# A change to a kernel

A Trainium2 kernel in raw Bass. Each change is traced through the code before it is run; then its result is given, and at the end why.

## The inputs

The reference program's inputs, by name, type and shape:

~~~text
x: float32 [2, 512, 512]
ctx_2048: float32 [2, 1024, 512]
mask_BxS2_bk0: bool [2, 1024]
mask_BxS2_ff1: float32 [2, 1024]
L0_attn_Wq: float32 [512, 512]
L0_attn_Wk: float32 [512, 512]
L0_attn_Wv: float32 [512, 512]
L0_attn_Wo: float32 [512, 512]
L0_ffn_gate_weight: float32 [16, 512]
L0_ffn_e_score_correction_bias: float32 [16]
L0_ffn_gate_proj: float32 [16, 352, 512]
L0_ffn_up_proj: float32 [16, 352, 512]
L0_ffn_down_proj: float32 [16, 512, 352]
L0_ffn_shared_gate_w: float32 [704, 512]
L0_ffn_shared_up_w: float32 [704, 512]
L0_ffn_shared_down_w: float32 [512, 704]
L1_attn_w_in: float32 [3072, 512]
L1_attn_w_out: float32 [512, 2048]
L1_attn_rms_w: float32 [512]
L1_xattn_Wq: float32 [512, 512]
L1_xattn_bq: float32 [512]
L1_xattn_Wk: float32 [512, 512]
L1_xattn_bk: float32 [512]
L1_xattn_Wv: float32 [512, 512]
L1_xattn_bv: float32 [512]
L1_xattn_Wqf: float32 [64, 32]
L1_xattn_Wkf: float32 [64, 32]
L1_xattn_Wo: float32 [512, 512]
L1_xattn_bo: float32 [512]
L1_ffn_w_shared1: float32 [512, 352]
L1_ffn_w_shared2: float32 [352, 512]
L1_ffn_w1: float32 [8, 512, 352]
L1_ffn_w2: float32 [8, 352, 512]
L1_ffn_w_router: float32 [512, 8]
~~~

## The kernel

This version passes the check below. Parts that the changes do not touch are left out, as marked.

~~~python
from contextlib import ExitStack
import concourse.bass as bass
from concourse import mybir
F32 = mybir.dt.float32
F32R = mybir.dt.float32r
BF16 = mybir.dt.bfloat16
I32 = mybir.dt.int32
U8 = mybir.dt.uint8
ALU = mybir.AluOpType
ACT = mybir.ActivationFunctionType
AX = mybir.AxisListType
P = 128
B, T, D = 2, 512, 512
NTOK = B * T
NT = NTOK // P
TT = T // P
# ... lines 17 to 25 left out
class Signal:
    def __init__(self, sem):
        self.sem, self.value, self.by, self.planned, self.raised = sem, {}, {}, 0, {}
    def plan(self, key, by=1):
        assert key not in self.value, key
        self.planned += by
        self.value[key], self.by[key] = self.planned, by
    def after(self, *key):
        return self.sem, self.value[key]
    def up(self, *key):
        step = 16 if self.by[key] >= 16 else 1
        self.raised[key] = self.raised.get(key, 0) + step
        assert self.raised[key] <= self.by[key], key
        return self.sem, step
class Chain:
    def __init__(self, sem):
        self.sem, self.n = sem, 0
    def up(self):
        self.n += 1
        return self.sem, 1
    def now(self):
        return self.sem, self.n
class Kernel:
# ... lines 49 to 55 left out
    def event(self, name, stage=""):
# ... lines 57 to 60 left out
    def constants(self, t):
        e = self.pool
        self.ones, self.earlier = self.sb("ones", [P], BF16), self.sb("earlier", [P], BF16)
        self.upto, self.full, self.number = self.sb("upto", [16, 16]), self.sb("full", [7]), self.sb("number", [64])
# ... lines 65 to 72 left out
        e.memset(self.upto[:, :, :], 1.0).then_inc(*s_ones.up())
# ... lines 74 to 85 left out
        self.pool_registers = [self.pool.alloc_register(f"expert{i}") for i in range(5)]
# ... lines 87 to 102 left out
    def sb(self, name, shape, dt=F32, scope=None):
        return (scope or self.ctx).enter_context(self.nc.sbuf_tensor(name, [P] + list(shape), dt))
def product(pe, out, lhs, rhs, first=True, last=True, check=True):
# ... lines 106 to 118 left out
class Norm:
    def __init__(self, k, name, sb, y=None, rms=None, banks=None):
# ... lines 121 to 128 left out
        self.s_shift, self.s_x, self.s_w = k.event("shift", "n"), k.event("moved", "n"), k.event("rms", "n")
# ... lines 130 to 140 left out
    def _inverse_root(self):
# ... lines 142 to 145 left out
        e.tensor_scalar(i.bitcast(I32), i.bitcast(I32), -1.0, float(0x5F3759DF), ALU.mult, ALU.add).then_inc(*d.up())
# ... lines 147 to 188 left out
    def dve_shift(self):
# ... lines 190 to 195 left out
        e.sem_inc(*self.s_shift.up(self.name))
# ... lines 197 to 277 left out
    def pool_tile(self, i):
# ... lines 279 to 283 left out
        if i == NT - 1:
            m.then_inc(*self.s_x.up(self.name))
class Attention:
    SLOTS, SR, TR, OB = 3, 4, 3, 7
# ... lines 288 to 298 left out
        sb = lambda nm, shape, dt=F32: k.sb(f"{name}_{nm}", shape, dt, s)
# ... lines 300 to 311 left out
        self.PH, self.PL = [PHL[:, i, :] for i in range(2)], [PHL[:, 2 + i, :] for i in range(2)]
        self.top, self.total, self.inv = (sb(x, [self.SLOTS, 4]) for x in ("top", "total", "inv"))
# ... lines 314 to 358 left out
    def split(self, m):
# ... lines 360 to 365 left out
        if n in self.SPLIT:
            c, ahead = self.SPLIT[n]
            if j + ahead < self.STEPS:
                of.append((j + ahead, c))
        return of
    def plan(self):
        k, N = self.k, self.name
        sig = lambda x: k.event(x, "a")
        self.s_w = [sig("w0"), sig("w1")]
        self.s_cs = sig("cs")
        self.s_turn = [sig("turn0"), sig("turn1")]
        self.s_stack = [[sig(f"stack{s}{part}") for part in range(2)] for s in range(2)]
        self.s_proj, self.s_vt, self.s_s, self.s_tp, self.s_av, self.s_out = map(sig, (
            "proj", "vt", "s", "tp", "av", "out"))
        self.s_whi, self.s_hi, self.s_vev, self.s_vhi, self.s_ex, self.s_phi, self.s_ohi, self.s_rhi = map(
            sig, ("whi", "hi", "vev", "vhi", "ex", "phi", "ohi", "rhi"))
        self.s_lo, self.s_vlo, self.s_mx, self.s_inv, self.s_plo, self.s_x, self.s_olo, self.s_p1, self.s_p3 = map(
            sig, ("lo", "vlo", "mx", "inv", "plo", "x", "olo", "p1", "p3"))
        self.s_zero, self.s_wlo, self.s_p2, self.s_nrm = map(sig, ("zero", "wlo", "p2", "nrm"))
# ... lines 385 to 402 left out
        for m in self.loops:
# ... lines 404 to 406 left out
            for x in self.fill(m):
# ... lines 408 to 438 left out
                else:
                    self.s_out.plan((N,) + x[1:])
                    self.s_x.plan((N,) + x[1:])
# ... lines 442 to 462 left out
        up, dn = slice(0, hd), slice(hd, P)
# ... lines 464 to 471 left out
        e, N = self.k.sp, self.name
# ... lines 473 to 517 left out
    def pool(self, entry):
        e, N = self.k.pool, self.name
# ... lines 520 to 528 left out
        last = self.causal[:, T - P:T]
        e.wait_ge(*self.k.g.now())
        e.affine_select(out=last, in_=last, compare_op=ALU.is_ge, fill=MASKED, base=0, pattern=[[-1, P]],
# ... lines 532 to 557 left out
        e, N = self.k.pool, self.name
# ... lines 559 to 561 left out
    def act(self, entry):
        e, N = self.k.act, self.name
# ... lines 564 to 566 left out
        for m in self.loops:
# ... lines 568 to 575 left out
            if 0 <= m < self.M:
                sl = m % self.SLOTS
                for ci, chunk in enumerate(self.CHUNKS):
                    e.wait_ge(*self.s_mx.after(N, m, chunk[-1][0]))
                    for i, off in chunk:
                        E = self.E[sl][:, self.E_AT[i]:self.E_AT[i] + P * (i + 1)]
                        x = e.activation(E, E, ACT.Exp, scale=-1.0, bias=self.top[:, sl, i:i + 1],
# ... lines 583 to 597 left out
            if 3 <= m < self.M + 3 and self.jobs[m - 3][3] == self.heads - 1:
                j, b, r, h = self.jobs[m - 3]
                e.wait_ge(*self.s_av.after(N, m - 3))
                e.activation(self.QH[:, r, b * T:b * T + T], self.k.bank[self.OB][:, :], ACT.Copy).then_inc(
                    *self.s_ohi.up(N, j, r, b))
    def _act_rotated(self, m):
        e, N = self.k.act, self.name
# ... lines 605 to 612 left out
    def _act_weights(self, j, c):
        e, N = self.k.act, self.name
        r = self.raw_slot[j, c]
        e.wait_ge(*self.s_w[r].after(N, j, c))
        if j:
            e.wait_ge(*(self.s_out.after(N, j - 1, NT - 1) if c >= self.wt else self.s_proj.after(N, j - 1, c, B - 1)))
        e.activation(self.WH[:, c, :, :], self.raw[:, r, :, :], ACT.Copy).then_inc(*self.s_whi.up(N, j, c))
    def _act_fill(self, m):
        e, N = self.k.act, self.name
# ... lines 622 to 648 left out
    def dve(self, entry, loaded=None):
        e, N, X = self.k.dve, self.name, self.k.X
# ... lines 651 to 660 left out
        for m in self.loops:
            if m == self.M and self.rotary is None:
                e.wait_ge(*self.k.s_cleared.after())
            if 0 <= m < self.M:
                sl = m % self.SLOTS
                for ci, chunk in enumerate(self.CHUNKS):
                    bank = self.k.bank[self.score_bank[m, ci]]
                    e.wait_ge(*self.s_s.after(N, m, ci))
                    for i, off in chunk:
                        w = P * (i + 1)
                        e.tensor_tensor_reduce(self.E[sl][:, self.E_AT[i]:self.E_AT[i] + w], self.causal[:, T - w:T],
                                               bank[:, off:off + w], -1.0, HUGE, ALU.add, ALU.min,
                                               self.top[:, sl, i:i + 1]).then_inc(*self.s_mx.up(N, m, i))
# ... lines 674 to 694 left out
            if 3 <= m < self.M + 3 and self.jobs[m - 3][3] == self.heads - 1:
# ... lines 696 to 698 left out
                low_part(e, self.QL[:, r, a], self.k.bank[self.OB][:, :], self.QH[:, r, a]).then_inc(
                    *self.s_olo.up(N, j, r, b))
    def _dve_rotate(self, x):
        e, N, s = self.k.dve, self.name, self.slot[x]
# ... lines 703 to 708 left out
    def _dve_fill(self, m):
        e, N, X = self.k.dve, self.name, self.k.X
        for x in self.fill(m):
# ... lines 712 to 727 left out
            else:
                _, j, g = x
                e.wait_ge(*self.s_out.after(N, j, g))
                if j:
                    e.wait_ge(*self.s_x.after(N, j - 1, g))
                elif g == 0 and self.norm.rms is not None:
                    e.wait_ge(*self.norm.s_x.after(N))
                e.tensor_tensor(X[:, g, :], bank[:, :], X[:, g, :], ALU.add).then_inc(*self.s_x.up(N, j, g))
                if j == self.STEPS - 1:
                    e.wait_ge(*self.s_x.after(N, j, g))
                    self.k.row_stats(g)
    def pe(self, entry):
        e, N = self.k.pe, self.name
# ... lines 741 to 758 left out
    def _pe_fill(self, m, emptied):
        e, N, Q = self.k.pe, self.name, self.qtiles
        y = lambda kk, a: (self.k.YH[:, kk, a], self.k.YL[:, kk, a])
        for x in self.fill(m):
# ... lines 763 to 785 left out
            else:
# ... lines 787 to 797 left out
                emptied[bk] = self.s_x.after(N, j, g)
    def _pe_scores(self, m, emptied):
        e, N = self.k.pe, self.name
# ... lines 801 to 823 left out
        e, N, sl = self.k.pe, self.name, m % self.SLOTS
# ... lines 825 to 838 left out
    def _pe_values(self, m, emptied):
        e, N = self.k.pe, self.name
# ... lines 841 to 843 left out
        if h == 0 and self.OB in emptied:
            e.wait_ge(*emptied[self.OB])
        for ci, chunk in enumerate(self.TCHUNKS):
            e.wait_ge(*self.s_plo.after(N, m, ci))
            for sblk, _ in chunk:
                a = slice(self.P_AT[sblk], self.P_AT[sblk] + T - sblk * P)
                t = product(e, self.k.bank[self.OB][:, sblk * P:T],
                            [(self.VH[:, h, b * TT + sblk, :], self.VL[:, h, b * TT + sblk, :])],
                            [(self.PH[m % 2][:, a], self.PL[m % 2][:, a])],
                            first=h == 0 and sblk == 0, last=h == self.heads - 1 and ci == 2)
        t.then_inc(*self.s_av.up(N, m))
        if h == self.heads - 1:
            emptied[self.OB] = self.s_olo.after(N, j, r, b)
    def projections_done(self):
        return self.s_proj.after(self.name, *[x[1:] for m in self.loops for x in self.fill(m) if x[0] == "P"][-1])
    def end(self):
        self.scope.close()
        return self.s_x.after(self.name, self.STEPS - 1, NT - 1)
class Memory:
    HALF = CT // 2
    def __init__(self, k, ctxT, ctx_rows, mask):
        self.k, self.ctxT, self.rows, self.mask = k, ctxT, ctx_rows, mask
        self.scale = float(D) ** -0.5
        self.scope = s = ExitStack()
        sb = lambda nm, shape, dt=F32: k.sb(f"m_{nm}", shape, dt, s)
# ... lines 869 to 871 left out
        self.ma, self.mf = sb("ma", [B, SC], U8), sb("mf", [SC])
        self.mb, self.valid, self.ones = sb("mb", [B, SC], BF16), sb("valid", [B]), sb("ones", [P], BF16)
        self.E = [sb(f"E{i}", [SC]) for i in range(2)]
        self.PH, self.PL = [sb(f"PH{i}", [SC], F32R) for i in range(2)], [sb(f"PL{i}", [SC], F32R) for i in range(2)]
        self.top, self.total = sb("top", [NT, 2]), sb("total", [NT, 2])
        self.nb, self.inv = sb("nb", [NT]), sb("inv", [NT])
        self.norm = Norm(k, "m", lambda nm, shape: sb(f"n_{nm}", shape), banks=list(range(NT)))
        sig = lambda x: k.event(x, "m")
        self.s_mask, self.s_c0, self.s_c1, self.s_r = map(sig, ("mask", "c0", "c1", "r"))
        self.s_ones, self.s_mf, self.s_mb, self.s_clo_pool, self.s_rlo_pool = map(
            sig, ("ones", "mf", "mb", "clo_pool", "rlo_pool"))
        self.s_valid, self.s_clo_dve, self.s_rlo_dve = map(sig, ("valid", "clo_dve", "rlo"))
        self.s_chi, self.s_rhi, self.s_phi, self.s_ex = map(sig, ("chi", "rhi", "phi", "ex"))
        self.s_s, self.s_tp, self.s_out = map(sig, ("s", "tp", "out"))
        self.s_nb, self.s_plo, self.s_x = map(sig, ("nb", "plo", "x"))
        self.s_mask.plan((), 32)
        self.s_ones.plan(())
        for b in range(B):
# ... lines 890 to 901 left out
        for i in range(NT):
# ... lines 903 to 906 left out
            for s_ in (self.s_out, self.s_nb, self.s_x):
# ... lines 908 to 910 left out
    def sp(self, entry):
        e = self.k.sp
        e.wait_ge(*entry)
        for b in range(B):
            e.dma_start(self.ma[:, b, :], self.mask[b].rearrange("(a n) -> a n", a=1).broadcast_to([P, SC])).then_inc(
                *self.s_mask.up())
        for b in range(B):
# ... lines 918 to 1033 left out
    def _dve_top(self, n):
        e, d, nb = self.k.dve, self.k.d, self.nb[:, n:n + 1]
        for h in range(2):
            e.wait_ge(*self.s_s.after(n, h))
            e.tensor_reduce(self.top[:, n, h:h + 1], self.k.bank[(2 * n + h) % 4][:, :], AX.X, ALU.max).then_inc(*d.up())
        e.wait_ge(*d.now())
        e.tensor_reduce(nb, self.top[:, n, :], AX.X, ALU.max, negate=True).then_inc(*d.up())
# ... lines 1041 to 1055 left out
    def _dve_add(self, i):
# ... lines 1057 to 1059 left out
        e.scalar_tensor_tensor(out=X[:, i, :], in0=self.k.bank[6 + i % 2][:, :], scalar=self.inv[:, i:i + 1], in1=X[:, i, :],
                               op0=ALU.mult, op1=ALU.add).then_inc(*self.s_x.up(i))
        e.wait_ge(*self.s_x.after(i))
# ... lines 1063 to 1088 left out
    def _pe_out(self, i, emptied):
# ... lines 1090 to 1099 left out
        emptied[bk] = self.s_x.after(i)
# ... lines 1101 to 1111 left out
    def _pe_scores(self, i, emptied):
# ... lines 1113 to 1117 left out
        for h in range(2):
# ... lines 1119 to 1121 left out
            product(e, self.k.bank[bk][:, :], [(self.k.YH[:, kk, ts], self.k.YL[:, kk, ts]) for kk in range(KD)],
                    [(self.CH[:, kk, a], self.CL[:, kk, a]) for kk in range(KD)], last=False)
# ... lines 1124 to 1128 left out
    def end(self):
        self.scope.close()
        return self.s_x.after(NT - 1)
class Mixture:
    XB, OB, UB, DB = 3, 2, 3, 3
    def __init__(self, k, name, w_up, w_down, routed, shared, gated, router, bias, top):
        self.k, self.name, self.w_up, self.w_down = k, name, w_up, w_down
        self.R, self.shared, self.gated, self.router, self.bias, self.top = routed, shared, gated, router, bias, top
        self.NR = (top * NTOK + routed * (P - 1)) // P
        self.scope = s = ExitStack()
        sb = lambda nm, shape, dt=F32: k.sb(f"{name}_{nm}", shape, dt, s)
        self.sb = sb
        R, cols = routed, INNER * (2 if gated else 1)
# ... lines 1142 to 1149 left out
        xb, ob = sb("xb", [self.XB * D]), sb("ob", [self.OB * D])
        self.xb, self.ob = ([x[:, i * D:(i + 1) * D] for i in range(n)] for x, n in ((xb, self.XB), (ob, self.OB)))
        self.scratch, self.taken = {"early": xb, "late": ob}, {"early": 0, "late": 0}
        self.XH, self.XL = sb("XH", [KD, P], F32R), sb("XL", [KD, P], F32R)
        self.gate = sb("gate", [INNER])
        self.HH, self.HL = sb("HH", [3, P], F32R), sb("HL", [3, P], F32R)
        self.rw, self.RH, self.RL = sb("rw", [KD, R]), sb("rh", [KD, R], F32R), sb("rl", [KD, R], F32R)
        self.bs, self.sc, self.den = sb("bs", [R]), sb("sc", [NT, R]), sb("den", [NT])
# ... lines 1158 to 1164 stand in the diff
        self.first, self.last = NT, NT + self.NR - 1
        self.groups = 4 if bias is not None else 1
        self.experts = [0] + [shared + g * (R // self.groups) + x for x in range(R // self.groups)
                              for g in range(self.groups)] + list(range(1, shared))
        self.plan()
    def scratched(self, name, where, shape):
        n = 1
# ... lines 1172 to 1186 left out
    def out_bank(self, n):
        return 6 if n < self.first else 6 + n % 2
# ... lines 1189 to 1192 left out
    def plan(self):
        k, N = self.k, self.name
        sig = lambda x: k.event(x, "f")
        self.s_router, self.s_bias = sig("router"), sig("bias")
        self.s_up, self.s_down = sig("up"), sig("down")
        self.s_xin = [sig(f"x_in{i}") for i in range(self.XB)]
        self.s_kept = [sig(f"kept{i}") for i in range(self.OB)]
        self.s_uhi_act, self.s_dhi_act, self.s_rhi, self.s_prob = map(sig, ("uhi_act", "dhi_act", "rhi", "prob"))
        self.s_xhi, self.s_gate, self.s_hthi = map(sig, ("xhi", "gate", "hthi"))
# ... lines 1202 to 1208 stand in the diff
        self.s_across, self.s_turned = sig("across"), sig("turned")
        self.s_logits, self.s_pos, self.s_xt, self.s_g, self.s_u, self.s_ht, self.s_out = map(
            sig, ("logits", "pos", "xt", "g", "u", "ht", "out"))
        self.s_router.plan((N,), 16)
        if self.bias is not None:
            self.s_bias.plan((N,), 16)
        else:
            self.s_shifted.plan((N,))
        for s_ in (self.s_rhi, self.s_rlo, self.s_logits, self.s_prob, self.s_chosen, self.s_pos, self.s_place,
                   self.s_owner, self.s_ends):
            s_.plan((N,))
        for b in range(B):
# ... lines 1221 to 1224 left out
        for i in range(2):
            self.s_dhi_act.plan((N, i))
        for w in range(len(self.experts)):
            self.s_up.plan((N, w), 16)
            for s_ in (self.s_ulo, self.s_dlo) + ((self.s_uhi, self.s_dhi) if w else ()):
                s_.plan((N, w))
            self.s_down.plan((N, w), 32)
# ... lines 1232 to 1250 stand in the diff
            if kind == "routed":
                self.s_xin[i % self.XB].plan((N, i), 16)
                self.s_kept[i % self.OB].plan((N, i), 16)
                for s_ in (self.s_xt, self.s_xhi, self.s_xlo):
                    s_.plan((N, i))
        for j in range(self.top):
# ... lines 1257 to 1266 stand in the diff
    def buffer(self, w):
        return (self.s_ulo.value[self.name, w]) % self.UB
    def down_buffer(self, w):
        return (self.s_dlo.value[self.name, w]) % self.DB
    def sp(self, entry):
        e, N = self.k.sp, self.name
# ... lines 1273 to 1277 left out
        for n in range(self.first - 2, self.last + 3):
            i = n + 2 - self.first
            if i < self.NR:
                if i < self.top:
                    e.wait_ge(*self.s_sent[i].after(N))
                if i >= self.XB:
                    e.wait_ge(*self.s_xt.after(N, i - self.XB))
                e.dma_start(self.xb[i % self.XB], self.k.table[i * P:i * P + P, :]).then_inc(
                    *self.s_xin[i % self.XB].up(N, i))
            i = n - 2 - self.first
            if i >= 0:
# ... lines 1289 to 1301 stand in the diff
        self._load_up(0)
        self._load_down(0)
        e.wait_ge(*self.norm.s_y.after(N, NT - 1))
        for kk in range(KD):
            e.wait_ge(*self.s_uhi_act.after(N, kk))
            m = low_part(e, self.UL[:, self.buffer(0), kk, :], self.uraw[:, kk, :], self.UH[:, self.buffer(0), kk, :])
        m.then_inc(*self.s_ulo.up(N, 0))
# ... lines 1309 to 1312 left out
        m.then_inc(*self.s_dlo.up(N, 0))
# ... lines 1314 to 1317 left out
        for j in range(self.top):
# ... lines 1319 to 1321 left out
            for i in range(NT):
                e.indirect_dma_start(out=self.k.table[0:self.NR * P, :],
                                     out_offset=bass.IndirectOffsetOnAxis(ap=self.idx[:, j, i:i + 1], axis=0),
                                     in_=self.rows[i], in_offset=None).then_inc(*self.s_sent[j].up(N))
# ... lines 1326 to 1328 left out
        e.wait_ge(*self.s_ends.after(N))
        for w in range(4, W + 1):
            if (w - 4) % 4 == 0:
                n = min(4, W + 1 - w)
                regs = self.k.pool_registers[0:n]
                self._load_bounded(e, self.k.pool_loaded[0:n], regs, self.ends[0:1, w - 4:w - 4 + n])
            e.wait_ge(self.s_out.sem, regs[(w - 4) % 4])
            e.sem_inc(*self.s_passed.up(N, w))
# ... lines 1337 to 1370 stand in the diff
            e.reg_alu(reg, x, 1, ALU.max)
    def _pool_add(self, j, i):
        e, X, row, g = self.k.pool, self.k.X, self.back[j % 2][i], self.k.g
        e.wait_ge(*self.s_got[j % 2][i].after(self.name, j))
        e.tensor_scalar(row, row, self.wj[:, j, i:i + 1], 0.0, ALU.mult, ALU.add).then_inc(*g.up())
        e.wait_ge(*g.now())
        if j:
            e.wait_ge(*self.added[j - 1, i])
        e.tensor_tensor(X[:, i, :], X[:, i, :], row, ALU.add).then_inc(*g.up())
        self.added[j, i] = g.now()
    def _gather(self, j, i):
        self.k.pool.indirect_dma_start(
            out=self.back[j % 2][i], out_offset=None, in_=self.k.table[0:self.NR * P, :],
            in_offset=bass.IndirectOffsetOnAxis(ap=self.idx[:, j, i:i + 1], axis=0)).then_inc(
            *self.s_got[j % 2][i].up(self.name, j))
    def halves(self):
        return (slice(0, P), slice(0, 2)), (slice(0, 96), slice(2, 3))
    def _load_up(self, w):
        e, N = self.k.pool, self.name
        if w:
            e.wait_ge(*self.s_ulo.after(N, w - 1))
        e.dma_start(self.uraw[:, :, :], self.w_up[self.experts[w]]).then_inc(*self.s_up.up(N, w))
# ... lines 1393 to 1395 left out
    def _load_down(self, w):
        e, N, x = self.k.pool, self.name, self.experts[w]
        if w:
            e.wait_ge(*self.s_dlo.after(N, w - 1))
# ... lines 1400 to 1402 left out
    def _up(self, w):
        e, N, b = self.k.pool, self.name, self.buffer(w)
# ... lines 1405 to 1407 left out
        low_part(e, self.UL[:, b, :, :], self.uraw[:, :, :], self.UH[:, b, :, :]).then_inc(*self.s_ulo.up(N, w))
        if w + 1 < len(self.experts):
            self._load_up(w + 1)
    def _down(self, w):
        e, N, b = self.k.pool, self.name, self.down_buffer(w)
# ... lines 1413 to 1419 left out
        m.then_inc(*self.s_dlo.up(N, w))
        if w + 1 < len(self.experts):
            self._load_down(w + 1)
    def act(self, entry):
        e, N, bank = self.k.act, self.name, self.k.bank
# ... lines 1425 to 1435 left out
        for n in range(len(self.steps)):
            if n == self.first:
# ... lines 1438 to 1442 left out
            if self.first <= n < self.last:
                self._act_rows(n + 1 - self.first)
# ... lines 1445 to 1451 left out
        e, N = self.k.act, self.name
        e.wait_ge(*self.s_across.after(N, b))
        e.activation(self.ob[b][0:self.R, :], self.k.bank[4 + b][0:self.R, :], ACT.Copy).then_inc(*self.s_turned.up(N, b))
    def _act_rows(self, i):
        e, N = self.k.act, self.name
        e.wait_ge(*self.s_xt.after(N, i))
        if i >= 1:
            e.wait_ge(*(self.s_u if self.gated else self.s_g).after(N, self.first + i - 1))
# ... lines 1460 to 1462 left out
        e, N, b, db = self.k.act, self.name, self.buffer(0), self.down_buffer(0)
# ... lines 1464 to 1477 left out
    def dve(self, entry):
        e, N, X, bank = self.k.dve, self.name, self.k.X, self.k.bank
# ... lines 1480 to 1485 left out
        adds, done = self.adds, 0
# ... lines 1487 to 1489 left out
        for n in range(len(self.steps) + 1):
            if n == self.first:
                self._evict(n - 1)
                self._dve_rows(0)
            if n < len(self.steps) and self.gated:
# ... lines 1495 to 1500 left out
            if self.first <= n < self.last:
                self._dve_rows(n + 1 - self.first)
            if n >= 1 and n != self.first:
                self._evict(n - 1)
            if n < len(self.steps):
                e.wait_ge(*self.s_hthi.after(N, n))
                for ps, cs, src in self._transposed():
                    m = low_part(e, self.HL[ps, cs, :], src, self.HH[ps, cs, :])
                m.then_inc(*self.s_htlo.up(N, n))
            if n < NT:
                self._some(routing, 200 if n == NT - 1 else 10 if self.gated else 7)
# ... lines 1512 to 1520 stand in the diff
        for _ in range(n):
            next(steps, None)
    def _dve_rows(self, i):
        e, N = self.k.dve, self.name
        e.wait_ge(*self.s_xhi.after(N, i))
        low_part(e, self.XL[:, :, :], self.k.bank[0][:, :].rearrange("p (c t) -> p c t", c=KD),
                 self.XH[:, :, :]).then_inc(*self.s_xlo.up(N, i))
    def _evict(self, n):
        e, N, X = self.k.dve, self.name, self.k.X
        kind, x, i = self.steps[n]
        e.wait_ge(*self.s_out.after(N, n))
        if kind == "shared":
            if i in self.x_last:
                e.wait_ge(*self.x_last[i])
            e.tensor_tensor(X[:, i, :], self.k.bank[self.out_bank(n)][:, :], X[:, i, :], ALU.add).then_inc(*self.s_ev.up(N, n))
            self.x_last[i] = self.s_ev.after(N, n)
        else:
            if i >= self.OB:
                e.wait_ge(*self.s_kept[i % self.OB].after(N, i - self.OB))
            e.tensor_copy(self.ob[i % self.OB], self.k.bank[self.out_bank(n)][:, :]).then_inc(*self.s_ev.up(N, n))
    def _add(self, j, i):
        e, N, X = self.k.dve, self.name, self.k.X
        e.wait_ge(*self.s_got[j % 2][i].after(N, j))
        e.wait_ge(*self.x_last[i])
        e.scalar_tensor_tensor(out=X[:, i, :], in0=self.back[j % 2][i], scalar=self.wj[:, j, i:i + 1], in1=X[:, i, :],
                               op0=ALU.mult, op1=ALU.add).then_inc(*self.s_x.up(N, j, i))
        self.x_last[i] = self.s_x.after(N, j, i)
        if j == self.top - 1 and self.bias is not None:
            e.wait_ge(*self.x_last[i])
            self.k.row_stats(i)
    def _ranks(self, v, same, before, ge, top):
# ... lines 1552 to 1567 left out
        e.tensor_scalar(before, before, 0.5 - top, None, ALU.is_ge).then_inc(*d.up())
# ... lines 1569 to 1574 left out
    def _largest(self, v, above):
        e, d, R, top = self.k.dve, self.k.d, self.R, self.top
        best, nth, both = self.banked(0, 384, [NT, 8]), self.banked(7, 256, [NT, R]), self.banked(7, 384, [NT, R])
        of, equal = self.scratched("of", "early", [NT]), self.scratched("equal", "early", [NT, R])
# ... lines 1579 to 1583 left out
        least = best[:, :, top - 1:top].broadcast_to([P, NT, R])
# ... lines 1585 to 1598 left out
        e.scalar_tensor_tensor(out=both, in0=nth, scalar=float(top), in1=equal, op0=ALU.is_le,
# ... lines 1600 to 1604 left out
    def _route(self):
        e, d, N, R = self.k.dve, self.k.d, self.name, self.R
        early = lambda name, shape: self.scratched(name, "early", shape)
# ... lines 1608 to 1610 left out
        self.go, chosen = self.banked(7, P, [NT, R]), early("chosen", [NT, R])
# ... lines 1612 to 1617 left out
        kept = self.taken["early"]
        if self.bias is not None:
# ... lines 1620 to 1622 left out
            ch, pair, gs = early("ch", [NT, R]), early("pair", [NT * G, 6]), early("gs", [NT, G])
            gt, before = early("gt", [NT * G, S_]), self.banked(0, 320, [NT, G])
            ge = [early(f"ge{i}", [NT, G]) for i in range(2)]
# ... lines 1626 to 1652 left out
        else:
            factor = 1.0
            mx = early("mx", [NT])
# ... lines 1656 to 1672 left out
        C, self.taken["early"] = chosen, kept
# ... lines 1674 to 1683 left out
        order = late("order", [NT, R])
        e.wait_ge(*d.now())
        e.tensor_tensor(order, nth, mine, ALU.mult).then_inc(*d.up())
        yield
        more, tiles, below = early("more", [R, 7]), self.banked(0, 480, [R]), early("below", [R, R])
        end, before, place = late("end", [R]), early("before", [R]), late("place", [NT, R])
# ... lines 1690 to 1700 left out
        e.scalar_tensor_tensor(out=below, in0=tiles.rearrange("p (a r) -> p a r", a=1).broadcast_to([P, R, R]),
                               scalar=1.0, in1=self.k.upto[:, 0:R, 0:R], op0=ALU.add, op1=ALU.mult).then_inc(*d.up())
        yield
        e.wait_ge(*d.now())
        e.tensor_reduce(end, below, AX.X, ALU.add).then_inc(*d.up())
        yield
        e.wait_ge(*d.now())
        e.scalar_tensor_tensor(out=before, in0=end, scalar=1.0, in1=tiles, op0=ALU.subtract,
# ... lines 1709 to 1711 left out
        e.scalar_tensor_tensor(out=place, in0=before.rearrange("p (a r) -> p a r", a=1).broadcast_to([P, NT, R]),
                               scalar=float(P), in1=self.k.bank[0][:, 0:NT * R].rearrange("p (t r) -> p t r", r=R),
# ... lines 1714 to 1716 left out
        one, spot = [ones[:, 0:NT, :], ones[:, NT:, :]], late("spot", [self.top, NT])
        e.wait_ge(*self.s_place.after(N))
        for j in range(self.top):
            if j >= 2:
                e.wait_ge(*self.s_idx.after(N, j - 2))
            e.scalar_tensor_tensor(out=one[j % 2], in0=order, scalar=float(j + 1), in1=place,
# ... lines 1723 to 1730 left out
        yield from self._tables(end, ones, late("count", [self.NR]))
# ... lines 1732 to 1750 left out
        for j in range(self.top):
            e.wait_ge(*d.now())
            e.scalar_tensor_tensor(out=one[j % 2], in0=order, scalar=float(j + 1), in1=share,
# ... lines 1754 to 1756 left out
            e.tensor_reduce(self.wj[:, j, :], one[j % 2], AX.X, ALU.add).then_inc(*d.up())
            yield
        e.wait_ge(*d.now())
    def _tables(self, end, ones, count):
        e, d, N, R, NR = self.k.dve, self.k.d, self.name, self.R, self.NR
        past = ones[:, :, :].rearrange("p n r -> p (n r)").bitcast(BF16).rearrange("p (n r) -> p n r", r=R)
        e.tensor_scalar(self.ends[0:1, 0:R], end[0:1, :], float(self.s_out.value[N, NT - 1]), None, ALU.add).then_inc(
# ... lines 1764 to 1771 stand in the diff
            if a:
                e.wait_ge(*d.now())
            e.tensor_tensor(past[0:1, 0:n, :], self.k.number[0:1, a:a + n].rearrange("p (s a) -> p s a", a=1).broadcast_to([1, n, R]),
                            end[0:1, :].rearrange("p (a r) -> p a r", a=1).broadcast_to([1, n, R]), ALU.is_ge).then_inc(*d.up())
            yield
            e.wait_ge(*d.now())
            e.tensor_reduce(count[0:1, a:a + n], past[0:1, 0:n, :], AX.X, ALU.add).then_inc(*d.up())
            yield
        e.wait_ge(*d.now())
        e.tensor_scalar(self.owner[0:1, 0:NR], count[0:1, 0:NR], float(R - 1), float(self.s_ulo.value[N, 1]), ALU.min,
                        ALU.add).then_inc(*self.s_owner.up(N))
        yield
    def pe(self, entry):
        e, N, bank = self.k.pe, self.name, self.k.bank
        e.wait_ge(*entry)
        self.norm.pe(self._pe_logits)
        for b in range(B):
            self._pe_turn_logits(b)
        emptied = {i: self.norm.s_lo.after(N, NT - 4 + i) for i in range(4)}
        emptied.update({4 + b: self.s_turned.after(N, b) for b in range(B)})
        emptied[7] = self.s_place.after(N)
        at = {}
        for n in range(len(self.steps) + 1):
            if n == self.first:
                self._pe_down(n - 1, at, emptied)
                self._pe_rows(0, emptied)
            if n < len(self.steps):
# ... lines 1799 to 1801 left out
            if self.first <= n < self.last:
                self._pe_rows(n + 1 - self.first, emptied)
            if n >= 1 and n != self.first:
                self._pe_down(n - 1, at, emptied)
            if n < len(self.steps):
# ... lines 1807 to 1813 left out
        e, N = self.k.pe, self.name
# ... lines 1815 to 1822 left out
        e, N, R = self.k.pe, self.name, self.R
# ... lines 1824 to 1831 left out
    def _pe_turn_logits(self, b):
        e, N, R = self.k.pe, self.name, self.R
# ... lines 1834 to 1837 left out
        if b == B - 1:
            m.then_inc(*self.s_logits.up(N))
    def _pe_places(self, emptied):
        e, N, R = self.k.pe, self.name, self.R
# ... lines 1842 to 1851 left out
    def _weights_at(self, n, at):
        e, N = self.k.pe, self.name
        kind, x, i = self.steps[n]
        if kind == "shared":
            w = 0 if x == 0 else len(self.experts) - 1
            if i == 0:
                e.wait_ge(*self.s_ulo.after(N, w))
# ... lines 1859 to 1863 left out
        if i % 8 == 0:
            m = min(8, self.NR - i)
            self._load_bounded(e, self.k.pe_loaded[0:m], self.k.pe_registers[i // 8 % 2][0:m], self.owner[0:1, i:i + m])
        reg = self.k.pe_registers[i // 8 % 2][i % 8]
        v = e.snap(reg, min_val=1, max_val=64)
        e.wait_ge(self.s_ulo.sem, reg)
        at[n] = (reg, bass.ds(v % self.UB, 1), bass.ds(v % self.DB, 1))
    def _pe_up(self, n, at, emptied):
        e, N, bank = self.k.pe, self.name, self.k.bank
        kind, x, i = self.steps[n]
        self._weights_at(n, at)
        buf = at[n][1]
        if kind == "shared":
# ... lines 1877 to 1882 left out
        for x, done in ((0, self.s_g), (1, self.s_u)) if self.gated else ((0, self.s_g),):
# ... lines 1884 to 1886 left out
            product(e, bank[bk][:, 0:INNER], lhs, [(flat(self.UH[:, buf, kk, a]), flat(self.UL[:, buf, kk, a]))
                                                   for kk in range(KD)]).then_inc(*done.up(N, n))
            emptied[bk] = (self.s_hid if x else self.s_gate).after(N, n)
    def _pe_down(self, n, at, emptied):
        e, N, bk = self.k.pe, self.name, self.out_bank(n)
        kind, x, i = self.steps[n]
        reg, _, buf = at[n]
        if reg is None:
            if i == 0:
                e.wait_ge(*self.s_dlo.after(N, 0 if x == 0 else len(self.experts) - 1))
        else:
            e.wait_ge(self.s_dlo.sem, reg)
# ... lines 1899 to 1906 left out
        emptied[bk] = self.s_ev.after(N, n)
    def done(self, i):
        return self.s_x.after(self.name, self.top - 1, i)
    def end(self):
        self.scope.close()
        return self.s_x.after(self.name, self.top - 1, NT - 1)
class Linear:
# ... lines 1914 to 1916 left out
    def __init__(self, k, t, free):
# ... lines 1918 to 1920 left out
        sb = lambda nm, shape, dt=F32: k.sb(f"lin_{nm}", shape, dt, s)
# ... lines 1922 to 1925 left out
        self.W = {"k": (W1H, W1L), "v": (W2H, W2L), "q": (W1H, W1L), "o": (W2H, W2L)}
# ... lines 1927 to 1939 left out
        self.acc = sb("acc", [B * NP, 2 * VA])
        self.zerob = sb("zerob", [3 * 4 * VA], BF16)
        self.kvH, self.kvL = sb("kvH", [B * NP, 2 * VA], F32R), sb("kvL", [B * NP, 2 * VA], F32R)
# ... lines 1943 to 1950 left out
        sig = lambda x: k.event(x, "l")
        self.s_w, self.s_small, self.s_fr, self.s_ctx, self.s_am, self.s_bo = map(
            sig, ("w", "small", "fr", "ctx", "am", "bo"))
        self.s_frz, self.s_zero, self.s_flo, self.s_wlo_pool, self.s_clo_pool = map(
            sig, ("frz", "zero", "flo", "wlo", "clo_pool"))
        self.s_whi, self.s_fhi, self.s_chi, self.s_khi, self.s_vhi, self.s_kfhi = map(
            sig, ("whi", "fhi", "chi", "hi", "vhi", "kfhi"))
        self.s_kvhi, self.s_qhi, self.s_qfhi, self.s_ohi = map(sig, ("kvhi", "qhi", "qfhi", "ohi"))
        self.s_wlo_dve, self.s_clo_dve, self.s_klo, self.s_v, self.s_kf, self.s_vlo, self.s_kflo = map(
            sig, ("wlo_dve", "clo_dve", "lo", "v", "kf", "vlo", "kflo"))
        self.s_acc, self.s_kvlo, self.s_qlo, self.s_qflo, self.s_o, self.s_olo, self.s_x = map(
            sig, ("acc", "kvlo", "qlo", "qflo", "o", "olo", "x"))
        self.s_k, self.s_vp, self.s_f, self.s_c, self.s_sum = map(sig, ("proj", "vt", "av", "xt", "ht"))
        self.s_q, self.s_qf, self.s_read, self.s_ot, self.s_out = map(sig, ("g", "u", "s", "ot", "out"))
# ... lines 1965 to 1976 left out
        for b in range(B):
# ... lines 1978 to 1998 left out
        for b in range(B):
# ... lines 2000 to 2005 left out
            for i in range(TT):
# ... lines 2007 to 2009 left out
                for s_ in (self.s_ot, self.s_ohi, self.s_olo, self.s_out, self.s_x):
# ... lines 2011 to 2015 left out
    def weights(self, x, kk, a):
        return self.W[x][0][:, kk, a], self.W[x][1][:, kk, a]
# ... lines 2018 to 2028 left out
    def sp(self, entry):
# ... lines 2030 to 2044 left out
        for b in range(B):
# ... lines 2046 to 2062 left out
        for event, which in ((self.s_clo_pool, self.pools(b, h)), (self.s_clo_dve, range(KD))):
# ... lines 2064 to 2066 left out
    def pool(self, entry):
# ... lines 2068 to 2080 left out
        for b in range(B):
# ... lines 2082 to 2101 left out
    def act(self, entry):
# ... lines 2103 to 2108 left out
        for b in range(B):
            if b:
                self._context_high(b, 0, range(KD))
            for i in range(CT):
                if i == 2:
                    self._context_high(b, 1, range(KD))
                if b == B - 1 and i == CT - 2:
# ... lines 2116 to 2134 left out
        e.wait_ge(*self.s_c.after(B - 1, CT - 1))
        for b in range(B):
# ... lines 2137 to 2159 left out
    def _sums_high(self):
        e = self.k.act
        e.wait_ge(*self.s_acc.after(B - 1, 7))
# ... lines 2163 to 2165 left out
    def _weights_high(self, x, which):
        e = self.k.act
        e.wait_ge(*self.s_w.after(x))
        for kk in which:
            e.activation(self.W[x][0][:, kk, :], self.raws(x)[:, kk, :], ACT.Copy).then_inc(*self.s_whi.up(x, kk))
# ... lines 2171 to 2183 left out
    def dve(self, entry):
# ... lines 2185 to 2192 left out
        for b in range(B):
# ... lines 2194 to 2196 left out
            for i in range(CT):
# ... lines 2198 to 2203 left out
                if b == B - 1 and i == CT - 1:
# ... lines 2205 to 2222 left out
        for b in range(B):
# ... lines 2224 to 2238 left out
            for i in range(TT + 2):
# ... lines 2240 to 2245 left out
                if i >= 2:
                    x = X[:, b * TT + i - 2, :]
                    e.wait_ge(*self.s_out.after(b, i - 2))
                    e.tensor_tensor(x, bank[2 + i % 2][:, :], x, ALU.add).then_inc(*self.s_x.up(b, i - 2))
                    e.wait_ge(*self.s_x.after(b, i - 2))
# ... lines 2251 to 2259 left out
        before = (b, i - 1) if i else (b - 1, CT - 1)
# ... lines 2261 to 2294 left out
    def pe(self, entry):
# ... lines 2296 to 2298 left out
        for b in range(B):
# ... lines 2300 to 2314 left out
        for b in range(B):
# ... lines 2316 to 2327 left out
    def _pe_keys(self, b, h, emptied):
# ... lines 2329 to 2333 left out
        for c in range(KD):
            if c in emptied:
                e.wait_ge(*emptied[c])
            for kk in range(KD):
                if b == 0 and h == 0 and c == 0:
                    e.wait_ge(*self.s_clo_dve.after(0, 0, kk))
                m = product(e, self.k.bank[c][:, :], [self.weights("k", kk, slice(c * P, c * P + P))],
                            [(self.CH[:, kk, hs], self.CL[:, kk, hs])], first=kk == 0, last=kk == KD - 1)
# ... lines 2342 to 2428 left out
    def _pe_project(self, b, i, emptied):
# ... lines 2430 to 2437 left out
        emptied[r] = self.s_x.after(b, i)
    def end(self):
        self.scope.close()
        return self.s_x.after(B - 1, TT - 1)
def program(nc, t):
    with ExitStack() as ctx:
# ... lines 2444 to 2448 left out
        s_zero, s_ident, s_identb, s_end = (k.event(x) for x in ("zeroed", "ident", "identb", "stored"))
# ... lines 2450 to 2467 left out
        k.ahead = ExitStack()
        k.context_ahead(t["ctxT"])
        entry = None
        stages = (
                lambda: Attention(k, "a0", t["a0_qkv"], t["a0_wo"], heads=4, qtiles=1, hd=32),
                lambda: Memory(k, t["ctxT"], t["ctx"], t["mem_mask"]),
                lambda: Mixture(k, "f0", t["f0_up"], t["f0_down"], routed=16, shared=2, gated=True,
                                router=t["f0_router"], bias=t["f0_bias"], top=6),
                lambda: Attention(k, "a1", t["a1_qkv"], t["a1_wo"], heads=2, qtiles=4, hd=64, rotary=t["rotary"],
                                  rms=t["rms_w"]),
                lambda: Linear(k, t, stage.projections_done()),
                lambda: Mixture(k, "f1", t["f1_up"], t["f1_down"], routed=8, shared=1, gated=False,
                                router=t["f1_router"], bias=None, top=2))
        for make in stages:
            stage = make()
            stage.sp(entry)
            stage.pool(entry)
            stage.act(entry)
            if entry is None:
                stage.dve(entry, loaded)
            else:
                stage.dve(entry)
            stage.pe(entry)
# ... lines 2491 to 2497 stand in the diff
        k.sp.wait_ge(*s_end.after())
_OUT = [((B, T, D), "float32")]
def _laid_out(i):
    import numpy as np
    c = np.ascontiguousarray
    def by_rows(w):
        return w.reshape(KD, P, -1).transpose(1, 0, 2)
    def qkv(wq, wk, wv):
        steps = np.stack([np.concatenate([by_rows(x) for x in parts], axis=2) for parts in zip(wq, wk, wv)])
        return c(steps.reshape(4, P, KD, -1, P).transpose(0, 1, 3, 2, 4))
# ... lines 2508 to 2510 left out
    a["ctxT"] = c(ctx.transpose(0, 2, 1).reshape(B, KD, P, SC).transpose(0, 2, 1, 3))
    a["ctx"] = c(ctx.reshape(B, CT, P, D).transpose(0, 2, 1, 3))
# ... lines 2513 to 2530 left out
    up = np.stack(two(i["L0_ffn_shared_up_w"]) + list(i["L0_ffn_up_proj"]))
# ... lines 2532 to 2548 left out
    a["l_mask"] = i["mask_BxS2_ff1"].reshape(B, CT, P).transpose(0, 2, 1)
# ... lines 2550 to 2562 left out
~~~

## The check

Each version is built for the chip and then run in the instruction-level simulator with its race detector on. The run must end, and the outputs must be finite and agree with the reference within bounds. A version can fail by a data race, a semaphore race, a deadlock, NaN or inf, wrong values, a read of memory that it has not written, or a refusal by the build. The simulator fills memory that was never written with NaN and refuses most reads of bytes that still belong to an earlier tile.

## Change 1, to the kernel above

~~~diff
--- before.py
+++ after.py
@@ -1158,7 +1158,7 @@
         self.chosen = sb("chosen", [NT + 1, R], BF16)
         self.idx = sb("idx", [top, NT], mybir.dt.uint32)
         self.wj = sb("wj", [top, NT])
-        self.owner, self.ends = sb("owner", [64], mybir.dt.int32), sb("ends", [R + 2], mybir.dt.int32)
+        self.owner, self.ends = sb("owner", [64], mybir.dt.int32), sb("ends", [R + top], mybir.dt.int32)
         self.norm = Norm(k, name, lambda nm, shape: sb(f"n_{nm}", shape), self.rows)
         self.steps = [("shared", 0, i) for i in range(NT)] + [("routed", None, i) for i in range(self.NR)] + [
             ("shared", x, i) for x in range(1, shared) for i in range(NT)]
@@ -1202,7 +1202,7 @@
         self.s_uhi, self.s_ulo, self.s_dhi, self.s_dlo = map(sig, ("uhi", "ulo", "dhi", "dlo"))
         self.s_sent = [sig(f"sent{j}") for j in range(6)]
         self.s_got = [[sig(f"got{x}_{i}") for i in range(NT)] for x in range(2)]
-        self.s_passed = sig("passed")
+        self.s_passed, self.s_stored = sig("passed"), sig("stored")
         self.s_rlo, self.s_shifted, self.s_chosen, self.s_place, self.s_idx, self.s_owner, self.s_ends = map(
             sig, ("rlo", "shifted", "chosen", "place", "idx", "owner", "ends"))
         self.s_xlo, self.s_hid, self.s_htlo, self.s_ev, self.s_x = map(sig, ("xlo", "hid", "htlo", "ev", "x"))
@@ -1232,19 +1232,16 @@
         W = len(self.experts)
         for w in range(self.UB + 1, W + 1):
             self.s_passed.plan((N, w))
-            if w == min(self.R - self.top + 4, W):
-                self.s_passed.plan((N, "early", 0))
-            if w == (W - 1 if self.shared > 1 else W):
-                self.s_passed.plan((N, "early", 1))
+        for j in range(self.top):
+            self.s_passed.plan((N, "choice", j))
+        for i in range(self.NR):
+            self.s_stored.plan((N, i))
         for j in range(self.top):
             self.s_idx.plan((N, j))
             self.s_sent[j].plan((N,), 16 * NT)
         for n, (kind, _, i) in enumerate(self.steps):
             for s_ in (self.s_gate, self.s_hthi, self.s_htlo, self.s_ev, self.s_g, self.s_ht, self.s_out):
                 s_.plan((N, n))
-            if n == self.last and self.shared == 1:
-                for t in range(self.OB):
-                    self.s_ev.plan((N, "landed", t))
             if self.gated:
                 self.s_hid.plan((N, n))
                 self.s_u.plan((N, n))
@@ -1257,10 +1254,9 @@
             for i in range(NT):
                 self.s_got[j % 2][i].plan((N, j), 16)
         self.ahead = 2 if self.shared > 1 else 0
-        first = min(2, self.top)
-        self.order = [(j, i) for j in range(first) for i in range(NT)] + [
-            (j, i) for b in range(B) for j in range(first, self.top) for i in range(b * TT, b * TT + TT)]
-        self.adds = [x for x in self.order if x[0] >= self.ahead]
+        self.adds = [(j, i) for j, b in ([(2, 0), (3, 0), (2, 1), (4, 0), (3, 1), (5, 0), (4, 1), (5, 1)] if self.ahead
+                                         else [(j, b) for j in range(self.top) for b in range(B)])
+                     for i in range(b * TT, b * TT + TT)]
         for j, i in self.adds:
             self.s_x.plan((N, j, i))
         self.added = {}
@@ -1289,13 +1285,13 @@
                 e.wait_ge(*self.s_ev.after(N, self.first + i))
                 e.dma_start(self.k.table[i * P:i * P + P, :], self.ob[i % self.OB]).then_inc(
                     *self.s_kept[i % self.OB].up(N, i))
-    def sp_landed(self):
+                if i:
+                    self._stored(i - 1)
+        self._stored(self.NR - 1)
+    def _stored(self, i):
         e, N = self.k.sp, self.name
-        e.wait_ge(*self.s_ev.after(N, self.last))
-        for t in range(self.OB):
-            i = self.NR - self.OB + t
-            e.wait_ge(*self.s_kept[i % self.OB].after(N, i))
-            e.sem_inc(*self.s_ev.up(N, "landed", t))
+        e.wait_ge(*self.s_kept[i % self.OB].after(N, i))
+        e.sem_inc(*self.s_stored.up(N, i))
     def pool(self, entry):
         e, N, W = self.k.pool, self.name, len(self.experts)
         e.wait_ge(*entry)
@@ -1337,34 +1333,34 @@
             if w < W:
                 self._up(w)
                 self._down(w)
-            if w == min(self.R - self.top + 4, W):
-                for j in range(self.top):
-                    e.wait_ge(*self.s_sent[j].after(N))
-                self._gather_early(0)
-            if w == W - 1 and self.shared > 1:
-                self._gather_early(1)
-        if self.shared == 1:
-            self._gather_early(1)
-        else:
-            for j in range(self.ahead):
-                for i in range(NT):
-                    self._pool_add(j, i)
-            for i in range(self.OB):
-                e.wait_ge(*self.s_kept[i].after(N, [t for t in range(self.NR) if t % self.OB == i][-1]))
-        for j, i in self.order[2 * NT:]:
-            e.wait_ge(*(self.added[j - 2, i] if j - 2 < self.ahead else self.s_x.after(N, j - 2, i)))
-            self._gather(j, i)
-    def _gather_early(self, j):
-        e, N, W = self.k.pool, self.name, len(self.experts)
-        if j:
-            e.wait_ge(*self.s_ulo.after(N, W - 1))
-            e.wait_ge(*self.s_dlo.after(N, W - 1))
-        reg = self.k.pool_registers[4]
+        for j in range(self.top):
+            e.wait_ge(*self.s_sent[j].after(N))
+        for j in range(2):
+            self._choice_stored(j)
+            if j:
+                e.wait_ge(*self.s_ulo.after(N, W - 1))
+                e.wait_ge(*self.s_dlo.after(N, W - 1))
+            for i in range(NT):
+                self._gather(j, i)
+        for j in range(self.ahead):
+            for i in range(NT):
+                self._pool_add(j, i)
+            self._choice_stored(j + 2)
+            for i in range(NT):
+                e.wait_ge(*self.added[j, i])
+                self._gather(j + 2, i)
+        for b in range(B):
+            for j in range(4, self.top):
+                if b == 0:
+                    self._choice_stored(j)
+                for i in range(b * TT, b * TT + TT):
+                    e.wait_ge(*self.s_x.after(N, j - 2, i))
+                    self._gather(j, i)
+    def _choice_stored(self, j):
+        e, reg = self.k.pool, self.k.pool_registers[4]
         self._load_bounded(e, self.k.pool_loaded[0:1], [reg], self.ends[0:1, self.R + j:self.R + j + 1])
-        e.wait_ge(self.s_ev.sem, reg)
-        e.sem_inc(*self.s_passed.up(N, "early", j))
-        for i in range(NT):
-            self._gather(j, i)
+        e.wait_ge(self.s_stored.sem, reg)
+        e.sem_inc(*self.s_passed.up(self.name, "choice", j))
     def _load_bounded(self, e, loaded, to, of):
         e.reg_load(loaded, of)
         for reg, x in zip(to, loaded):
@@ -1512,9 +1508,9 @@
             if n == self.last and self.ahead:
                 self.x_last.update({i: self.added[self.ahead - 1, i] for i in range(NT)})
             if n > self.last + 1:
-                for j, i in adds[done:done + 4]:
+                for j, i in adds[done:done + 5]:
                     self._add(j, i)
-                done = min(done + 4, len(adds))
+                done = min(done + 5, len(adds))
         for j, i in adds[done:]:
             self._add(j, i)
     def _some(self, steps, n):
@@ -1764,8 +1760,8 @@
             *d.up())
         yield
         x = R - self.top
-        e.tensor_scalar(self.ends[0:1, R:R + 2], end[0:1, x:x + 2], float(self.s_ev.value[N, NT - 1] + self.OB), None,
-                        ALU.add).then_inc(*self.s_ends.up(N))
+        e.tensor_scalar(self.ends[0:1, R:], end[0:1, x:], float(self.s_stored.value[N, 0] - 1), None, ALU.add).then_inc(
+            *self.s_ends.up(N))
         yield
         for a in range(0, NR, 4 * NT):
             n = min(4 * NT, NR - a)
@@ -2491,7 +2487,6 @@
             entry = stage.end()
             if make is stages[1]:
                 k.ahead.close()
-        stage.sp_landed()
         for i in range(NT):
             k.sp.wait_ge(*stage.done(i))
             k.sp.dma_start(rows(t["out"])[:, i:i + 1, :], k.X[:, i:i + 1, :]).then_inc(*s_end.up())
~~~

### Trace

1. Hunks in order.
   - `ends` grows from R+2 to R+top int32.
   - A new event `s_stored` is made.
   - `s_passed` gets keys "choice" j after the w keys. `s_stored` is planned once per routed tile. The "landed" increments of `s_ev` go.
   - `order` goes, and `adds` gets a new (j, half) order.
   - SP: after store i it runs `_stored(i - 1)`, with `_stored(NR - 1)` at the end.
   - Pool: gathers move behind the w loop, each choice behind `_choice_stored(j)`.
   - DVE: 4 adds per trip become 5.
   - `_tables`: `ends[0:1, R:]` is written from `end[0:1, x:]` plus the `s_stored` base.
   - `sp_landed` is no longer called.

2. Sizes. f0 has R=16, top=6, NR=(6144+2032)//128=63. f1 has R=8, top=2, NR=(2048+1016)//128=23. `ends` in f0 grows by 16 bytes per partition. `end[0:1, x:]` with x=10 has 6 elements and `ends[0:1, 16:]` has 6. In f1 both have 2. The highest column read is R+5=21 of 22. Pool waits for `s_ends` before its loop, so all the new columns have been written before `reg_load`.

3. Is the threshold off by one? `s_stored.value[N,0]-1` is the count before this stage. Tile i raises it to base+i+1, so base+end means that tiles 0..end-1 are stored. `_stored(i)` first waits for the full 16 on `s_kept[i%2]`, which is what the Trainium skill (DMA: Bandwidth & Descriptors) requires before the data counts as landed. The largest end is within NR, so the threshold can be reached. Choice j in expert order lies at or below expert R-top+j, which matches `end[x+j]`.

4. SP loop: n runs from 6 to 72 in f0. The store index n-2-8 ends at 62. `_stored` is called for 0..61 inside and 62 after, which is 63 calls for 63 plans. The wait on kept(i-1) depends only on a DMA already issued, so no cycle arises. The removed kept waits on Pool are covered by the later thresholds, because `s_stored` is raised only after kept.

5. Event name. `s_end` is `k.event("stored")` with stage "", and the new one is "stored" with stage "f". The body of `event` is left out, so whether these share a semaphore cannot be told and is not used.

6. `s_passed` order. f0 raises w=4..18 in the loop, then choice 0, 1, 2, 3, 4, 5, in plan order. f1 raises 4..9, then choice 0 and 1. Each key is raised once.

7. Pool gathers in f0. j=0 and j=1 come first, with `s_ulo`/`s_dlo` of W-1 awaited before j=1, as before. `_pool_add(0,i)` waits for got, then gather 2 into `back[0][i]` waits for `added[0,i]`, whose last op read the row. Gather 3 follows `added[1,i]`. Gather (4,i) waits for `s_x(2,i)`, and gather (5,i) for `s_x(3,i)`. The slot reuse is closed, and `s_got` sees j=0,2,4 or 1,3,5 in order.

8. Deadlock between DVE and Pool? DVE adds in the order (2,b0),(3,b0),(2,b1),(4,b0),(3,b1),(5,b0),(4,b1),(5,b1). Pool gathers (4,b0), (5,b0), (4,b1), (5,b1), needing x(2,b0), x(3,b0), x(2,b1), x(3,b1). Each need precedes the add that waits for it. `_evict(71)` waits for `added[1,0]`, which needs stored tiles up to at most step 70. `_evict(70)` is issued earlier, at n=71. No cycle is found.

9. The DVE trip count. Steps in f0 are 0..7 shared, 8..70 routed and 71..78 shared with i=0..7, so last=70 and len=79. The loop runs n=0..79. Trip n does `_evict(n-1)` and then, for n>71, a batch of adds. There are 8 groups of 4, which is 32 adds.
   - Before: n=72..79 took 4 each, so adds 28..31 fell in n=79, behind `_evict(78)`.
   - Now: 72 takes 0-4, 73 takes 5-9, 74 takes 10-14, 75 takes 15-19, 76 takes 20-24, 77 takes 25-29, and 78 takes 30-31.

10. Adds 28..31 are (5,4),(5,5),(5,6),(5,7). At n=77, `_evict(76)` has handled i=5, so 28 and 29 are fine. At n=78, `_evict(77)` has handled i=6, so add 30 is fine. Add 31 is (5,7), while the shared output for i=7 is step 78, evicted only at n=79.

11. First consequence: `_add(5,7)` meets `j == self.top - 1 and self.bias is not None` and runs `row_stats(7)` on an X[:,7,:] that lacks the second shared expert. `_evict(78)` then changes X and nothing recomputes the statistics. The next norm would use stale statistics for tile 7.

12. Second consequence: `end()` returns `s_x(N, 5, 7)`, the entry of stage a1, after `self.scope.close()`. Does that value still imply that f0's PE has finished? `_evict(78)` is the DVE instruction that waits for `s_out(78)`, and it now comes after this increment. The DVE work before it waits for `s_hthi(78)` and for `s_out` only to 77. PE's down product of step 78 starts after `s_htlo(78)` and reads HH, HL and the down weights of f0.

13. Who writes that memory after entry? a1's SP, Pool and ACT gate on `entry`. Their weight loads into `raw`, the `causal` work, and ACT's copies to `WH` for j=0 do not wait for PE; only `if j:` adds a PE wait. Those tensors come from space that f0 has just freed. The Trainium skill's architecture page says that the engines run in parallel and synchronise only through semaphores, so PE's reads of step 78 and these writes are unordered. The exact addresses are in unseen lines, but both stages hold large weight buffers from the same freed space, so an overlap is very probable.

14. Does X itself race? `_evict(78)` waits for `x_last[7]`, now `s_x(5,7)`, and writes X after the entry has been raised. Later readers behind DVE's norm work may be ordered, but the lines are left out. In f1, len(steps)=31 and n never exceeds last+1=31, so its adds run after every evict. The final stores wait for `s_x(1,i)`, so f1 is clean.

15. Weighing. The stored counter and the gather slots close. The batch of five does not: add (5,7) overtakes the last shared eviction of f0. That certainly gives stale statistics for one tile, and it also lets a1 start before PE's step 78 is ordered. The unordered reuse of freed SBUF would be met at the stage boundary, before any output comparison. The forecast is a data race, with wrong values as the fallback should no addresses overlap.

Verdict before the run: it fails with a data race (chance of passing: 6 in 100).

### Result

The version failed with a data race.

~~~text
RaceCondition: Single-core race (core 0)
WRITE(a1_KL) without proper synchronization with prior op READ(f0_DH) which is PE instruction #5005, but this WRITE is only synchronized with PE instructions through #4996.
Prior Instruction I-17812 :  PE Matmult out=[dt.float32@bank6_set:[[512, 128], [1, 512]]] in=[dt.float32r@f0_DH_set+1024:[[4608, 96], [1, 512]], dt.float32r@f0_HL_set+256:[[384, 96], [1, 128]]] start_tensor_calc=False stop_tensor_calc=True tile_size=(128, 128) tile_position=(0, 0)  update:S[out]++1
Current Instruction I-18312 :  PL Memset wait:S[x]>=72 out=[dt.float32@a1_KL_set:[[2048, 128], [1, 2048]]] mode=Const constant=0 
~~~

## Trying a fix

Steps 9, 10, 12 and 13 found it: `f0_DH` and `f0_HL` are read by PE #5005 while Pool's memset of `a1_KL` has only `S[x]>=72` and reaches PE #4996. Batches of four cure it; the last three stores need a wait when `end` stays below NR.

~~~diff
--- before.py
+++ after.py
@@ -1509,7 +1509,7 @@
                 self.x_last.update({i: self.added[self.ahead - 1, i] for i in range(NT)})
             if n > self.last + 1:
-                for j, i in adds[done:done + 5]:
+                for j, i in adds[done:done + 4]:
                     self._add(j, i)
-                done = min(done + 5, len(adds))
+                done = min(done + 4, len(adds))
         for j, i in adds[done:]:
             self._add(j, i)
@@ -1537,4 +1537,6 @@
     def _add(self, j, i):
         e, N, X = self.k.dve, self.name, self.k.X
+        if (j, i) == self.adds[-1]:
+            e.wait_ge(*self.s_stored.after(N, self.NR - 1))
         e.wait_ge(*self.s_got[j % 2][i].after(N, j))
         e.wait_ge(*self.x_last[i])
~~~

With four adds per trip, add (5,7) follows `_evict(78)`, so the entry count implies that PE has finished and the statistics see the final X. The wait on the last `s_stored` key also orders the tail DMA reads of `ob` before the entry. SP can reach that count without the last add, so no cycle arises. The risk left is a fault in the new gather order or in left-out lines, hidden until now. Chance of passing: 82 in 100.

The patched version passed the check.

The pass confirms that four adds per trip close the reported race; the line returns to its old value, so the batch of five is given up. The run did not test the added `s_stored` wait separately. "The last three stores need a wait when `end` stays below NR" is too broad: with `end` at 62 only tile 62 lacks one, and in f1 SP's own order already covers the final stores. Nothing is settled about the chip.

## Why change 1 failed

`end()` hands on the `s_x` value of (top-1, NT-1), so that add must follow a wait on all work that still reads memory which the next stage writes behind `entry` alone. Before the change, the batch of four put it behind `_evict(78)` and its `s_out` wait.

By the code, a second rule applies: `end` counts the tiles in use, at most NR. Pool's removed waits on `s_kept` covered the tail stores; the thresholds do not.

A chip could be harmed (not run): the Trainium skill's architecture page says that engines synchronise only through semaphores, so zeros could replace weights being read.

The trace in hindsight. The forecast was right. Steps 9, 10 and 12 decided it. Step 13 called the overlap "very probable", since the addresses are not printed; the message settles it, with a Pool memset of `a1_KL` as the writer. The stale statistics of step 11 are a second real fault; the patched version lacks it, because each last-choice add follows its tile's eviction.

Step 4 is wrong in saying that the removed waits "are covered by the later thresholds": those reach only tile `end`-1. Step 15 repeats the error where it says that the stored counter closes. No message showed that gap. Step 5 left open whether two events named "stored" share a semaphore; the patched version leaves both names as they are and passes.

To carry over. When a change alters how many operations each loop trip issues, recount the last trips and check that the operation whose semaphore value `end()` hands to the next stage still follows the last wait on every engine, and every DMA, that reads the freed memory.
